# A change to a kernel

A Trainium2 kernel in raw Bass. Each change is traced through the code before it is run; then its result is given, and at the end why.

## The inputs

From the reference program:

~~~python
kernel_name = 'mk_cond_resid_d1_seqx_r4_d7d879'
_drawn_inputs = setup_inputs
def setup_inputs(seed: int=0):
    np.random.seed(seed)
    _w = jnp.asarray
    def _rec_inputs():
        import jax
        import jax.numpy as jnp
        _rk = jax.random.key(seed)
        x = -0.0005207 + 1.001 * jax.random.normal(jax.random.fold_in(_rk, 1), (16, 256, 256), jnp.float32)
        _lenS = 256 - jax.random.randint(jax.random.fold_in(_rk, 7), (16,), 0, max(1, 256 // 4) + 1, jnp.int32)
        _lenS2 = 256 - jax.random.randint(jax.random.fold_in(_rk, 8), (16,), 0, max(1, 256 // 4) + 1, jnp.int32)
        fside_Bx8_0 = jax.random.uniform(jax.random.fold_in(_rk, 11), (16, 8), jnp.float32, 0.0, 0.556406)
        condB_sharedgateprob = jax.random.uniform(jax.random.fold_in(_rk, 12), (16,), jnp.float32, 0.0, 0.794948)
        return (x, fside_Bx8_0, condB_sharedgateprob)
    x, fside_Bx8_0, condB_sharedgateprob = _rec_inputs()
    def _L0_cond_setup():
        import jax, jax.numpy as jnp
        import numpy as np
        E, B, S, D, F = (8, 2, 256, 256, 1024)
        key = jax.random.key(seed)
        ks = jax.random.split(key, 9)
        sc_d = 1.0 / np.sqrt(D)
        sc_f = 1.0 / np.sqrt(F)
        hidden_states = jax.random.normal(ks[0], (B, S, D), dtype=jnp.float32)
        gating_probs = jax.nn.softmax(jax.random.normal(ks[1], (B, E), dtype=jnp.float32), axis=-1)
        shared_gate_prob = jax.nn.sigmoid(jax.random.normal(ks[2], (B, 1), dtype=jnp.float32))
        Wg = jax.random.normal(ks[3], (E, D, F), dtype=jnp.float32) * sc_d
        Wu = jax.random.normal(ks[4], (E, D, F), dtype=jnp.float32) * sc_d
        Wd = jax.random.normal(ks[5], (E, F, D), dtype=jnp.float32) * sc_f
        Sg = jax.random.normal(ks[6], (D, F), dtype=jnp.float32) * sc_d
        Su = jax.random.normal(ks[7], (D, F), dtype=jnp.float32) * sc_d
        Sd = jax.random.normal(ks[8], (F, D), dtype=jnp.float32) * sc_f
        return {'hidden_states': hidden_states, 'gating_probs': gating_probs, 'shared_gate_prob': shared_gate_prob, 'Wg': Wg, 'Wu': Wu, 'Wd': Wd, 'Sg': Sg, 'Su': Su, 'Sd': Sd}
    _L0_cond_all = _L0_cond_setup()
    _L0_cond_in = {k: v for k, v in _L0_cond_all.items() if k in ('Wg', 'Wu', 'Wd', 'Sg', 'Su', 'Sd')}
    del _L0_cond_all
    return {'x': x, 'fside_Bx8_0': fside_Bx8_0, 'condB_sharedgateprob': condB_sharedgateprob, 'L0_cond_Wg': _L0_cond_in['Wg'], 'L0_cond_Wu': _L0_cond_in['Wu'], 'L0_cond_Wd': _L0_cond_in['Wd'], 'L0_cond_Sg': _L0_cond_in['Sg'], 'L0_cond_Su': _L0_cond_in['Su'], 'L0_cond_Sd': _L0_cond_in['Sd']}
def setup_inputs(seed=0):
    import zlib
    import numpy as np
    out = dict(_drawn_inputs(seed))
    spreads = {}
    factors = {}
    for name, (base, spread) in spreads.items():
        noise = np.random.default_rng([zlib.crc32(name.encode()), seed]).standard_normal(out[name].shape)
        drawn = base * np.exp(spread * noise) if base else spread * noise
        out[name] = jnp.asarray(drawn.astype(out[name].dtype))
    for name, factor in factors.items():
        out[name] = (out[name] * factor).astype(out[name].dtype)
    return out
~~~

## The kernel

This version passes the check below. Parts that the changes do not touch are left out, as marked.

~~~python
from contextlib import ExitStack
import concourse.bass as bass
from concourse import mybir
F32 = mybir.dt.float32
F32R = mybir.dt.float32r
ALU = mybir.AluOpType
ACT = mybir.ActivationFunctionType
P = 128
TOKENS = 512
P = 128
TOKENS = 512
SLOTS = 4
AHEAD = 2
D0, D1, A11, A12, S3, A22, S1, S2, S4 = range(9)
A21 = S3
# ... lines 16 to 19 left out
B11, T1, B21, T2, B22, T3, T4 = range(7)
X_FORMS = 7
X_SUM_AT = {2: T1, 4: T2, 6: T3, 8: T4}
X_HI_AT = {6: B11, 8: T1, 10: B21, 12: T2, 14: B22, 16: T3, 18: T4}
X_LO_AT = {10: B11, 12: T1, 14: B21, 16: T2, 18: B22, 20: T3, 22: T4}
X_EXPERTS = 3
U3_EXPERT = 3
OPENING_EXPERTS = 4
OPENING_DELAY = 8
HI_IN_UNIT = {7: 9}
# ... lines 30 to 36 stand in the diff
    TILES, _, DC, _ = xT.shape
    EXPERTS, CHUNKS, _, W_COLS = w.shape
    BATCH, ROUTED = probs.shape
    HALVES = BATCH // TILES
# ... lines 41 to 54 left out
    with ExitStack() as ctx:
        def sb(name, shape, dt=F32):
            return ctx.enter_context(nc.sbuf_tensor(name, shape, dt))
        def sem(name):
            return ctx.enter_context(nc.semaphore(name))
        acc = sb("acc", [P, TILES, DC, TOKENS])
        x_sum = sb("x_sum", [P, 4, TOKENS])
        x_hi = sb("x_hi", [P, 2, X_FORMS, TOKENS], F32R)
        x_lo = sb("x_lo", [P, 2, X_FORMS, TOKENS], F32R)
        tap_p5 = sb("tap_p5", [P, TOKENS])
        silu = sb("silu", [P, 2, TOKENS])
        u3_sum = sb("u3_sum", [P, 2, TOKENS])
        with ExitStack() as opening_only:
            def early(name, shape, dt=F32):
                return opening_only.enter_context(nc.sbuf_tensor(name, shape, dt))
# ... lines 70 to 115 left out
        def raw_of(s, first, last):
            return w_cols(w_raw, s, first, last)
        def hi_of(s, first, last):
            return w_cols(w_hi, s, first, last)
        def lo_of(s, first, last):
            return w_cols(w_lo, s, first, last)
        chain_ps = ctx.enter_context(nc.psum_tensor("chain_ps", [P, 2, TOKENS], F32))
        side_ps = ctx.enter_context(nc.psum_tensor("side_ps", [P, TOKENS], F32))
        p53_ps = ctx.enter_context(nc.psum_tensor("p53_ps", [P, TOKENS], F32))
        down_ps = ctx.enter_context(nc.psum_tensor("down_ps", [P, 2, DC, TOKENS], F32))
        q2_ps, q4_ps = down_ps[:, 0, 0, :], down_ps[:, 0, 1, :]
        q3_ps, q5_ps = down_ps[:, 1, 0, :], down_ps[:, 1, 1, :]
        x_loaded = [[sem(f"x_loaded{t}{c}") for c in range(DC)] for t in range(2)]
        pair_loaded = [sem(f"pair{g}_loaded") for g in range(1, GROUPS)]
        w_loaded = [sem(f"w_loaded{s}") for s in range(SLOTS)]
        d_loaded = [sem(f"d_loaded{s}") for s in range(SLOTS)]
# ... lines 132 to 139 left out
        w_hi_done = sem("w_hi_done")
        w_lo_done = sem("w_lo_done")
        d_sums = sem("d_sums")
        d_hi_done = sem("d_hi_done")
        d_lo_done = sem("d_lo_done")
        w0_sums = sem("w0_sums")
        w0_hi_done = sem("w0_hi_done")
# ... lines 147 to 152 stand in the diff
        p1_done = sem("p1_done")
        p2_done = sem("p2_done")
        p3_done = sem("p3_done")
        p4_done = sem("p4_done")
        p5_done = sem("p5_done")
        p6_done = sem("p6_done")
        p7_done = sem("p7_done")
# ... lines 160 to 163 left out
        p1_tapped = sem("p1_tapped")
        p5_tapped = sem("p5_tapped")
        u2_tapped = sem("u2_tapped")
        p1_seeded = sem("p1_seeded")
        silu_done = [sem(f"silu{t}_done") for t in range(2)]
        h_hi_done = [sem(f"h{t}_hi_done") for t in range(2)]
        form_hi = [sem(f"form{f}_hi") for f in range(X_FORMS)]
        form_lo = [sem(f"form{f}_lo") for f in range(X_FORMS)]
        h_summed = {f: sem(f"h_sum{f}") for f in (T1, T2, T3, T4)}
        gate0_done = sem("gate0_done")
        gate1_done = sem("gate1_done")
        u4_done = sem("u4_done")
        up1_done = sem("up1_done")
        h0_done = sem("h0_done")
        h1_done = sem("h1_done")
        h_lo_done = [sem(f"h{t}_lo_done") for t in range(2)]
# ... lines 180 to 189 left out
        def after(engine, signal, count):
            if not isinstance(count, int) or count > 0:
                engine.wait_ge(signal, count)
# ... lines 193 to 209 left out
        def _(sp):
# ... lines 211 to 223 left out
            def load_blocks(e, k):
                s = k % SLOTS
                sp.dma_start(raw_of(s, A11, A22), of(w, e, k)[:, 0:BLOCK_COLS]).then_inc(w_loaded[s], 16)
            def load_down(e, k):
                s = k % SLOTS
                sp.dma_start(raw_of(s, D0, D1), of(w, e, k)[:, BLOCK_COLS:]).then_inc(d_loaded[s], 16)
            def load_x(t, c):
                sp.dma_start(acc[:, t, c, :], xT[t, :, c, :]).then_inc(x_loaded[t][c], 16)
            def keep_gate(e, k):
                s = k % SLOTS
                for part, forms in enumerate((w_hi, w_lo)):
                    sp.dma_start(kept_of(kept_gate, e, k, part, 0, GATE_FORMS - 1), w_cols(forms, s, A11, S4).bitcast(F32)).then_inc(
                        kept_stored[s], 16
                    )
            def keep_down(e, k):
                s, j = k % SLOTS, k // 2
                first, last = (DA11, DA11) if k % 2 == 0 else (DA12, DA22)
                for part, forms in enumerate((w_hi, w_lo)):
                    sp.dma_start(
                        kept_of(kept_down, e, j, part, first, last), w_cols(forms, s, D0, D0 + last - first).bitcast(F32)
                    ).then_inc(kept_stored[s], 16)
            def keep_sums(e, j):
                for part, sums in enumerate((d_hi, d_lo)):
                    sp.dma_start(kept_of(kept_down, e, j, part, DS1, DS4), sums[:, j % 2].bitcast(F32)).then_inc(
                        sums_stored[j % 2], 16
                    )
# ... lines 250 to 267 stand in the diff
                load_blocks(0, 7)
                keep_gate(0, 2)
                keep_down(0, 2)
                sp.wait_ge(d_lo_done, 1)
# ... lines 272 to 279 left out
            def keep(e, k):
# ... lines 281 to 286 left out
                else:
                    sp.wait_ge(w_lo_done, n)
                keep_gate(e, k)
                keep_down(e, k)
                if isinstance(e, int) and e == EXPERTS - 1 and k == CHUNKS - 2:
                    for part, forms in enumerate((w_hi, w_lo)):
                        sp.dma_start(last_d21[:, part].bitcast(F32), w_cols(forms, s, D1, D1).bitcast(F32)).then_inc(
# ... lines 294 to 302 left out
            def fetch(g, e, k):
                sp.wait_ge(p4_done, group(g, e, k) - 3)
# ... lines 305 to 308 left out
            def first_fetches():
                sp.wait_ge(w_lo_done, PER - 1)
# ... lines 311 to 325 left out
            def store(g):
                for t in range(2):
# ... lines 328 to 333 left out
                    sp.dma_start(out[2 * g + t], acc[:, 2 * g + t]).then_inc(stored, 16)
            def store_block(t, c, signal, count):
                sp.wait_ge(signal, count)
                tile = 2 * (GROUPS - 1) + t
                sp.dma_start(out[tile, :, c, :], acc[:, tile, c, :]).then_inc(stored, 16)
# ... lines 339 to 389 left out
        def _(pool):
            def subtract(dst, a, b):
                return nc.gpsimd.tensor_tensor(dst, a, b, ALU.subtract)
            def weight_sums(n, s):
                def step(dst, a, b, op):
                    nc.gpsimd.tensor_tensor(raw_of(s, dst, dst), raw_of(s, a, a), raw_of(s, b, b), op).then_inc(w_sums, 1)
# ... lines 396 to 401 left out
            def down_sums(m, j):
# ... lines 403 to 405 left out
                subtract(s3, raw_of(a, D0, D0), raw_of(a, D1, D1)).then_inc(d_sums, 1)
                pool.wait_ge(d_sums, 4 * m + 1)
                subtract(s2, s1, raw_of(a, D0, D0)).then_inc(d_sums, 1)
                pool.wait_ge(d_sums, 4 * m + 3)
                subtract(s4, raw_of(b, D0, D0), s2).then_inc(d_sums, 1)
            def weight_lo(e, k):
                n, s = group(0, e, k), k % SLOTS
                pool.wait_ge(w_hi_done, 2 * n)
                if not isinstance(n, int) or n >= SLOTS:
                    pool.wait_ge(kept_stored[s], USE * (e * (CHUNKS // SLOTS) + k // SLOTS))
                subtract(lo_of(s, D0, S4), raw_of(s, D0, S4), hi_of(s, D0, S4).bitcast(F32)).then_inc(w_lo_done, 1)
            def down_lo(e, j):
# ... lines 418 to 421 left out
                subtract(d_lo[:, j % 2], d_raw[:, j % 2], d_hi[:, j % 2].bitcast(F32)).then_inc(d_lo_done, 1)
# ... lines 423 to 427 left out
            def x_form(g, form):
                x = [[acc[:, 2 * g + t, c, :] for t in range(2)] for c in range(DC)]
                if form == T1:
                    pool.wait_ge(pair_loaded[g - 1], 32)
                    pool.wait_ge(x_lo_done, X_FORMS * g)
                    subtract(x_sum[:, 0], x[0][1], x[0][0]).then_inc(x_sums, 1)
                elif form == T2:
                    pool.wait_ge(x_sums, 4 * g + 1)
                    subtract(x_sum[:, 1], x[1][1], x_sum[:, 0]).then_inc(x_sums, 1)
                elif form == T3:
                    subtract(x_sum[:, 2], x[1][1], x[0][1]).then_inc(x_sums, 1)
                elif form == T4:
                    pool.wait_ge(x_sums, 4 * g + 2)
                    subtract(x_sum[:, 3], x[1][0], x_sum[:, 1]).then_inc(x_sums, 1)
            def x_form_lo(g, form):
                pool.wait_ge(x_hi_done, X_FORMS * g + form + 1)
                subtract(x_lo[:, g % 2, form], x_source(g, form), x_hi[:, g % 2, form].bitcast(F32)).then_inc(x_lo_done, 1)
# ... lines 445 to 457 left out
            def pair_sums(e, k):
                n = group(0, e, k)
                uses = e * (CHUNKS // SLOTS) + k // SLOTS + 1
                pool.wait_ge(d_loaded[k % SLOTS], 16 * uses)
                pool.wait_ge(d_loaded[(k + 1) % SLOTS], 16 * uses)
# ... lines 463 to 474 left out
            def part_lo(s, first, last):
                return subtract(lo_of(s, first, last), raw_of(s, first, last), hi_of(s, first, last).bitcast(F32))
            def coefficients():
                pool.wait_ge(shared_loaded, 16)
                nc.gpsimd.tensor_scalar(routed_part[:], shared_sb[:], -1.0, 1.0, ALU.mult, ALU.add).then_inc(coef_steps, 1)
                nc.gpsimd.tensor_copy(coef[:, ROUTED * BATCH :], shared_sb[:]).then_inc(coef_steps, 1)
                pool.wait_ge(probs_loaded, 16)
                pool.wait_ge(coef_steps, 1)
                nc.gpsimd.tensor_tensor(
                    coef[:, 0 : ROUTED * BATCH].rearrange("p (e b) -> p e b", b=BATCH),
                    probs_sb[:].rearrange("p b e -> p e b"),
# ... lines 486 to 504 stand in the diff
                next_sums(0, 3)
                down_lo(0, 0)
                weight_lo(0, 4)
                pair_sums(0, 2)
# ... lines 509 to 520 left out
            def form_lo_of(form, q, count):
                pool.wait_ge(form_hi[form], count)
                subtract(h_forms[:, H_AT[form] + 1], h_full[form][:], h_forms[:, H_AT[form]].bitcast(F32)).then_inc(
                    form_lo[form], 1
                )
            def h_pair(g, e, j):
# ... lines 527 to 529 left out
                if started:
                    pool.wait_ge(h1_done, n)
                    pool.wait_ge(h_summed[T1], pc)
# ... lines 533 to 536 left out
                    subtract(h_t2[:], h_b1[:], h_t1[:]).then_inc(h_summed[T2], 1)
                    pool.wait_ge(h0_done, n)
                    pool.wait_ge(h_summed[T2], pc)
                    subtract(h_t4[:], h_b0[:], h_t2[:]).then_inc(h_summed[T4], 1)
                    subtract(h_t3[:], h_b1[:], h_a1[:]).then_inc(h_summed[T3], 1)
# ... lines 542 to 554 left out
                subtract(h_t1[:], h_a1[:], h_a0[:]).then_inc(h_summed[T1], 1)
# ... lines 556 to 558 left out
            def add_u3(g, t):
# ... lines 560 to 562 left out
                nc.gpsimd.tensor_tensor(a, u3_sum[:, g % 2], a, ALU.add).then_inc(u3_added, 1)
# ... lines 564 to 584 left out
            for t in range(2):
                a = acc[:, 2 * (GROUPS - 1) + t, 1, :]
                nc.gpsimd.tensor_tensor(a, u3_sum[:, (GROUPS - 1) % 2], a, ALU.add).then_inc(u3_added, 1)
        @block.tensor
        def _(pe):
            def product(bank, weights, moving, start, stop, goes_on=False):
                (w_high, w_low), (hi, lo) = weights, moving
                on = dict(skip_group_check=goes_on)
                nc.tensor.matmul(bank, w_high, hi, start=start, stop=False, **on)
                nc.tensor.matmul(bank, w_high, lo, start=False, stop=False, **on)
                return nc.tensor.matmul(bank, w_low, hi, start=False, stop=stop, **on)
            def made(s, form):
                return hi_of(s, form, form), lo_of(s, form, form)
            def two(slot, form):
                return slot[:, form * P : (form + 1) * P], slot[:, G_COLS + form * P : G_COLS + (form + 1) * P]
            def fetched(s, form):
# ... lines 601 to 610 stand in the diff
                )
            def first_w(part):
                pe.wait_ge(w0_lo_done, part + 1)
            def down0(k, start, stop, parts=range(DC), done=None):
                for c in parts:
                    last = product(
                        down_ps[:, 0, c, :], made(k % SLOTS, D0 + c), (h0_hi[:, k % 2], h0_lo[:, k % 2]), start, stop
                    )
                last.then_inc(down_done[0] if done is None else done, 1)
            def down1(k, start, stop, parts=range(DC), done=None):
                for c in parts:
                    last = product(down_ps[:, 1, c, :], made(k % SLOTS, D0 + c), (h1_hi[:], h1_lo[:]), start, stop)
# ... lines 623 to 689 stand in the diff
                down0((k - 2) % CHUNKS, start=isinstance(n, int) and n == 2, stop=False)
                p6_of(n, k)
                p2_of(n, k)
                p3_of(n, k)
# ... lines 694 to 700 stand in the diff
                1: ((0, CHUNKS - 2, 0), (0, CHUNKS - 2, 1)),
                6: ((1, CHUNKS - 1, 1),),
                4: ((1, CHUNKS - 1, 0),),
                2: ((0, CHUNKS - 1, 1), (0, CHUNKS - 1, 0)),
# ... lines 705 to 729 left out
            def last_down():
# ... lines 731 to 746 left out
                product(q3_ps, d12, h_b1_form, start=False, stop=True, goes_on=True).then_inc(q_done[3], 1)
                product(side_ps[:], d22, h_b1_form, start=False, stop=True, goes_on=True).then_inc(side_done, 1)
                h_b0_form = of_form(B21)
                product(q2_ps, d12, h_b0_form, start=False, stop=True, goes_on=True).then_inc(q_done[2], 1)
                product(q4_ps, d22, h_b0_form, start=False, stop=True, goes_on=True).then_inc(q_done[4], 1)
            def two_groups(g, e, j):
# ... lines 753 to 755 left out
                opening = first and g == 1
                before = pair_before(g, e, j)
                def down_step(number):
# ... lines 759 to 761 left out
                    for tile, k, c in OPENING_DOWN.get(number, ()):
                        if k < CHUNKS - 1:
                            pe.wait_ge(h_lo_done[0], PER - CHUNKS + k + 1)
                            down0(k, start=False, stop=False, parts=(c,), done=None if c == 1 else older_half_done)
                        elif tile == 0:
                            pe.wait_ge(h_lo_done[0], PER)
                            down0(k, start=False, stop=True, parts=(c,), done=last_half_done[0] if c == 1 else None)
                        else:
                            pe.wait_ge(h_lo_done[1], PER)
                            down1(k, start=False, stop=True, parts=(c,), done=last_half_done[1] if c == 1 else None)
                def p1(n, k):
                    uses = (g - 1) * (PER // SLOTS) + e * (CHUNKS // SLOTS) + k // SLOTS + 1
                    pe.wait_ge(gate_loaded[k % SLOTS], 16 * uses)
                    if opening and k == 0:
                        pe.wait_ge(h_lo_done[0], n - 1)
                    else:
                        pe.wait_ge(silu_done[0], n)
                    product(
                        chain_ps[:, k % 2, :], fetched(k % SLOTS, A11), x_of(g, B11, first and k == 0), start=True, stop=True
# ... lines 781 to 787 stand in the diff
                        p53_ps[:], fetched(k % SLOTS, S1), x_of(g, T1, first and k == 0), start=True, stop=True
                    ).then_inc(p5_done, 1)
                def p6(n, k):
                    pe.wait_ge(p1_seeded, n - PER + 1)
                    product(
                        chain_ps[:, k % 2, :], fetched(k % SLOTS, S2), x_of(g, T2, first and k == 0), start=False, stop=True, goes_on=True
                    ).then_inc(p6_done, 1)
                def p2(k):
                    product(
                        chain_ps[:, 1 - k % 2, :], fetched(k % SLOTS, A12), x_of(g, B21, first and k == 0), start=False, stop=True, goes_on=True
                    ).then_inc(p2_done, 1)
                def p7(n, k):
# ... lines 800 to 802 left out
                    ).then_inc(p7_done, 1)
                def p3(k):
                    product(
                        p53_ps[:], fetched(k % SLOTS, S4), x_of(g, B22, first and k == 0), start=False, stop=True, goes_on=True
                    ).then_inc(p3_done, 1)
# ... lines 808 to 844 left out
        def _(act):
            def weight_hi(e, k, part):
                n, s = group(0, e, k), k % SLOTS
                act.wait_ge(w_sums, 4 * n)
                act.wait_ge(d_loaded[s], 16 * (e * (CHUNKS // SLOTS) + k // SLOTS + 1))
                after(act, down_done[0], n - SLOTS + 1)
                if not isinstance(n, int) or n >= SLOTS:
                    act.wait_ge(kept_stored[s], USE * (e * (CHUNKS // SLOTS) + k // SLOTS))
                first, last = (D0, A22) if part == 0 else (S1, S4)
                nc.scalar.copy(hi_of(s, first, last), raw_of(s, first, last)).then_inc(w_hi_done, 1)
            def down_hi(e, j):
# ... lines 856 to 859 left out
                nc.scalar.copy(d_hi[:, j % 2], d_raw[:, j % 2]).then_inc(d_hi_done, 1)
            def ahead_of(e, k):
                return (e, k + AHEAD) if k + AHEAD < CHUNKS else (e + 1, k + AHEAD - CHUNKS)
            def x_form_hi(g, form):
                if form not in SUM_OF:
                    t, c = {B11: (0, 0), B21: (0, 1), B22: (1, 1)}[form]
                    full = acc[:, 2 * g + t, c, :]
                    if g == 0:
                        act.wait_ge(x_loaded[t][c], 16)
                    else:
                        act.wait_ge(pair_loaded[g - 1], 32)
                else:
                    src = SUM_OF[form]
                    full = x_sum[:, src] if g > 0 else down_ps[:, src // 2, src % 2, :]
                    act.wait_ge(x_sums, 4 * g + src + 1)
                after(act, p4_done, (g - 1) * PER)
                nc.scalar.copy(x_hi[:, g % 2, form], full).then_inc(x_hi_done, 1)
            def next_x(g, e, k, delay=0):
                at = e * CHUNKS + k - delay
                if g + 1 < GROUPS and isinstance(e, int) and at in X_HI_AT:
                    x_form_hi(g + 1, X_HI_AT[at])
            def h1_hi_of(n):
                act.wait_ge(h1_done, n + 1)
                after(act, down_done[1], n)
                nc.scalar.copy(h1_hi[:], side_ps[:]).then_inc(h_hi_done[1], 1)
            def h0_hi_of(n, k, full=None):
                act.wait_ge(h0_done, n + 1)
# ... lines 887 to 905 stand in the diff
                weight_hi(n // CHUNKS, n % CHUNKS, 0)
                weight_hi(n // CHUNKS, n % CHUNKS, 1)
            def unit(e, k):
                n = group(0, e, k)
                early = isinstance(n, int) and n < CHUNKS
# ... lines 911 to 939 left out
            def form_hi_of(form, number, ready, count, pc, full=None):
                act.wait_ge(ready, count)
                after(act, q_done[number], pc)
                nc.scalar.copy(h_forms[:, H_AT[form]], h_full[form][:] if full is None else full).then_inc(form_hi[form], 1)
            def silu1(n):
                act.wait_ge(p3_done, n + 1)
                nc.scalar.activation(p53_ps[:], p53_ps[:], ACT.Silu).then_inc(silu_done[1], 1)
            def two_groups(g, e, j):
                na, pc = group(g, e, 2 * j), pair(g, e, j)
# ... lines 949 to 955 stand in the diff
                    act.wait_ge(p2_done, n + 1)
                    act.wait_ge(h0_done, n)
                    nc.scalar.activation(silu[:, 0], chain_ps[:, 1 - k % 2, :], ACT.Silu).then_inc(silu_done[0], 1)
                if opening:
                    h1_hi_of(na - 1)
                else:
                    silu1(na - 1)
                    if isinstance(pc, int) and pc == 1:
# ... lines 964 to 984 left out
                form_hi_of(B11, 1, h0_done, nb, pc)
                form_hi_of(T1, 5, h_summed[T1], pc + 1, pc)
            act.wait_ge(warm_set, 1)
            nc.scalar.activation(warm[:], warm[:], ACT.Silu).then_inc(warmed, 1)
            def first_w_hi(first, last):
# ... lines 990 to 1034 stand in the diff
                for k in range(CHUNKS):
                    unit(e, k)
            with act.Fori(OPENING_EXPERTS, EXPERTS - 1) as e:
                for k in range(CHUNKS):
# ... lines 1039 to 1054 left out
        def _(dve):
# ... lines 1056 to 1067 left out
            def plus(dst, a, b):
                return nc.vector.tensor_tensor(dst, a, b, ALU.add)
            def minus(dst, a, b):
                return nc.vector.tensor_tensor(dst, a, b, ALU.subtract)
            def h0(g, e, k, n, dst=None):
                dve.wait_ge(p4_done, n + 1)
                dve.wait_ge(silu_done[0], n + 1)
                bank = chain_ps[:, k % 2, :]
# ... lines 1076 to 1086 stand in the diff
                after(dve, down_done[0], n - 1)
                full = chain_ps[:, k % 2, :] if full is None else full
                minus(h0_lo[:, k % 2], full, h0_hi[:, k % 2].bitcast(F32)).then_inc(h_lo_done[0], 1)
            def h1_lo_of(n):
                dve.wait_ge(h_hi_done[1], n + 1)
                after(dve, down_done[1], n)
# ... lines 1093 to 1110 stand in the diff
                    dve.wait_ge(last_half_done[t], 1)
                else:
                    dve.wait_ge(down_done[t], PER)
                a = acc[:, t, c, :]
                plus(a, down_ps[:, t, c, :], a).then_inc(added[t], 1)
            def unit(e, k):
                n = group(0, e, k)
                h1_lo_of(n - 1)
                h0(0, e if k > 0 else e - 1, (k - 1) % CHUNKS, n - 1)
                h0_lo_of(n - 1, k - 1)
                gate0(n)
                gate1(n)
# ... lines 1123 to 1130 stand in the diff
                plus(silu[:, 1], tap_p5[:], chain_ps[:, k % 2, :]).then_inc(up1_done, 1)
            def form_lo_of(form, count, full=None):
                dve.wait_ge(form_hi[form], count)
                full = h_full[form][:] if full is None else full
                minus(h_forms[:, H_AT[form] + 1], full, h_forms[:, H_AT[form]].bitcast(F32)).then_inc(form_lo[form], 1)
# ... lines 1136 to 1156 left out
            def two_groups(g, e, j):
# ... lines 1158 to 1162 left out
                opening = first and g == 1
# ... lines 1164 to 1191 left out
                if opening:
                    dve.wait_ge(w_lo_done, PER - 1)
                    dve.wait_ge(d_lo_done, PER_PAIRS)
                else:
                    dve.wait_ge(h_summed[T3], pc)
# ... lines 1197 to 1204 left out
                if second and g == 1:
                    add(1, 0)
                    add(0, 0)
                if second and g > 1:
                    finish_q(2, g - 1, [acc[:, 2 * (g - 1), 0, :]])
                    finish_q(3, g - 1, [acc[:, 2 * (g - 1) + 1, 0, :]])
                u4(nb, kb)
# ... lines 1212 to 1274 stand in the diff
                kb = CHUNKS - 1
                up0 = chain_ps[:, 1, :]
                a = [[acc[:, 2 * g + t, c, :] for c in range(DC)] for t in range(2)]
                form_lo_of(B11, count)
                up1(LAST, kb)
                h1(g, e, LAST, p53_ps[:])
                form_lo_of(T2, count, full=h_a1[:])
# ... lines 1282 to 1296 left out
                plus(a[1][1], side_ps[:], a[1][1]).then_inc(side_added, 1)
# ... lines 1298 to 1348 left out
~~~

## The check

Each version is built for the chip and then run in the instruction-level simulator with its race detector on. The run must end, and the outputs must be finite and agree with the reference within bounds. A version can fail by a data race, a semaphore race, a deadlock, NaN or inf, wrong values, a read of memory that it has not written, or a refusal by the build. The simulator fills memory that was never written with NaN and refuses most reads of bytes that still belong to an earlier tile.

## Change 1, to the kernel above

~~~diff
--- before.py
+++ after.py
@@ -30,7 +30,8 @@
 HI_BEHIND_UNIT = {1: 3, 2: 4, 3: 5, 4: 6, 5: 7, 6: 8}
 DOWN_HI_IN_UNIT = {2: 0, 5: 2, 6: 3, 7: 4}
 DOWN_HI_BEHIND_UNIT = {3: 1}
-FIRST_X_HI = (B11, T1, B21, B22, T2, T3, T4)
+FIRST_X = (B11, B21, B22, T1, T2, T3, T4)
+PLAIN = 1
 SUM_OF = {T1: 0, T2: 1, T3: 2, T4: 3}
 H_AT = {B11: 0, T1: 2, B22: 4, B21: 6, T2: 8, T3: 10, T4: 12}
 def moe_kernel(nc, xT, w, probs, shared_gate, out):
@@ -147,6 +148,9 @@
         w0_lo_done = sem("w0_lo_done")
         w1_hi_done = sem("w1_hi_done")
         w1_lo_done = sem("w1_lo_done")
+        w1_gate_lo_done = sem("w1_gate_lo_done")
+        b12_hi_done = sem("b12_hi_done")
+        b12_lo_done = sem("b12_lo_done")
         x_sums = sem("x_sums")
         x_hi_done = sem("x_hi_done")
         x_lo_done = sem("x_lo_done")
@@ -250,18 +254,19 @@
             def load_pair_tile(t):
                 sp.dma_start(acc[:, t], xT[t]).then_inc(pair_loaded[t // 2 - 1], 16)
             def first_keeps():
+                sp.wait_ge(w_lo_done, 1)
+                sp.wait_ge(w1_gate_lo_done, 1)
+                load_blocks(0, 5)
+                sp.wait_ge(w_lo_done, 2)
+                load_blocks(0, 6)
                 sp.wait_ge(w0_lo_done, 4)
                 load_blocks(0, 4)
-                sp.wait_ge(w_lo_done, 1)
-                load_blocks(0, 5)
                 keep_gate(0, 0)
-                keep_down(0, 0)
-                sp.wait_ge(w_lo_done, 2)
-                load_blocks(0, 6)
-                sp.wait_ge(w1_lo_done, 2)
+                sp.wait_ge(w1_lo_done, 1)
                 sp.wait_ge(d_sums, 4)
                 load_down(0, 4)
                 load_down(0, 5)
+                keep_down(0, 0)
                 keep_gate(0, 1)
                 keep_down(0, 1)
                 sp.wait_ge(w_lo_done, 3)
@@ -486,19 +491,29 @@
                     routed_part[:].unsqueeze(1).to_broadcast([P, ROUTED, BATCH]),
                     ALU.mult,
                 ).then_inc(coef_steps, 1)
+            def plain_chunk_sums():
+                def step(dst, a, b, op):
+                    nc.gpsimd.tensor_tensor(raw_of(0, dst, dst), raw_of(0, a, a), raw_of(0, b, b), op).then_inc(w0_sums, 1)
+                pool.wait_ge(w0_lo_done, 2)
+                step(S1, A21, A22, ALU.add)
+                step(S3, A11, A21, ALU.subtract)
+                pool.wait_ge(w0_sums, 1)
+                step(S2, S1, A11, ALU.subtract)
+                pool.wait_ge(w0_sums, 3)
+                step(S4, A12, S2, ALU.subtract)
             def first_chunks():
+                plain_chunk_sums()
                 next_sums(0, 0)
-                pool.wait_ge(w1_hi_done, 1)
-                part_lo(1, A11, A12).then_inc(w1_lo_done, 1)
+                coefficients()
                 pool.wait_ge(w_hi_done, 1)
                 part_lo(1, S3, S4).then_inc(w_lo_done, 1)
-                coefficients()
                 next_sums(0, 1)
                 next_sums(0, 2)
+                pool.wait_ge(w_hi_done, 2)
+                part_lo(2, D0, A22)
                 pool.wait_ge(w_hi_done, 3)
-                part_lo(2, D0, A22)
+                part_lo(2, S1, S4).then_inc(w_lo_done, 1)
                 pool.wait_ge(w_hi_done, 4)
-                part_lo(2, S1, S4).then_inc(w_lo_done, 1)
                 part_lo(1, D0, D1).then_inc(w1_lo_done, 1)
                 pair_sums(0, 0)
                 weight_lo(0, 3)
@@ -601,10 +616,10 @@
                 return two(gate_slot[s], form - A11)
             def x_of(g, form, first):
                 if first:
-                    pe.wait_ge(x_lo_done, X_FORMS * g + form + 1)
+                    pe.wait_ge(x_lo_done, X_FORMS * g + form + 1 if g > 0 else FIRST_X.index(form) + 1)
                 return x_hi[:, g % 2, form, :], x_lo[:, g % 2, form, :]
             def p4(g, k, n, first=False):
-                pe.wait_ge(up1_done, n + 1)
+                pe.wait_ge(up1_done, n + 1 - PLAIN)
                 weights = made(k % SLOTS, A22) if g == 0 else fetched(k % SLOTS, A22)
                 product(chain_ps[:, k % 2, :], weights, x_of(g, T4, first), start=False, stop=True, goes_on=True).then_inc(
                     p4_done, 1
@@ -623,67 +638,72 @@
                 last.then_inc(down_done[1] if done is None else done, 1)
             def p1_of(n, k):
                 s = k % SLOTS
-                opening = isinstance(n, int) and n == 0
-                if opening:
-                    first_w(0)
-                elif isinstance(n, int) and n == 1:
-                    pe.wait_ge(w1_lo_done, 1)
+                if isinstance(n, int) and n == 1:
+                    pe.wait_ge(w1_gate_lo_done, 1)
+                    pe.wait_ge(silu_done[0], 1)
                 else:
                     pe.wait_ge(w_lo_done, n)
-                after(pe, h_lo_done[0], n - 1)
-                product(chain_ps[:, k % 2, :], made(s, A11), x_of(0, B11, opening), start=True, stop=True).then_inc(p1_done, 1)
+                    pe.wait_ge(h_lo_done[0], n - 1)
+                product(chain_ps[:, k % 2, :], made(s, A11), x_of(0, B11, False), start=True, stop=True).then_inc(p1_done, 1)
             def p5_of(n, k):
-                opening = isinstance(n, int) and n == 0
-                after(pe, gate1_done, n)
+                opening = isinstance(n, int) and n == 1
                 if opening:
-                    first_w(1)
-                elif isinstance(n, int) and n == 1:
                     pe.wait_ge(w_lo_done, 1)
+                    pe.wait_ge(silu_done[1], 1)
+                else:
+                    pe.wait_ge(gate1_done, n - PLAIN)
                 product(p53_ps[:], made(k % SLOTS, S1), x_of(0, T1, opening), start=True, stop=True).then_inc(p5_done, 1)
             def p6_of(n, k):
-                pe.wait_ge(p1_tapped, n + 1)
-                opening = isinstance(n, int) and n == 0
+                pe.wait_ge(p1_tapped, n + 1 - PLAIN)
+                opening = isinstance(n, int) and n == 1
                 product(
                     chain_ps[:, k % 2, :], made(k % SLOTS, S2), x_of(0, T2, opening), start=False, stop=True, goes_on=True
                 ).then_inc(p6_done, 1)
             def p2_of(n, k):
-                after(pe, h_lo_done[1], n)
-                opening = isinstance(n, int) and n == 0
-                product(side_ps[:], made(k % SLOTS, A12), x_of(0, B21, opening), start=True, stop=True).then_inc(p2_done, 1)
+                pe.wait_ge(h_lo_done[1], n)
+                product(side_ps[:], made(k % SLOTS, A12), x_of(0, B21, False), start=True, stop=True).then_inc(p2_done, 1)
             def p3_of(n, k):
-                pe.wait_ge(p5_tapped, n + 1)
-                opening = isinstance(n, int) and n == 0
+                pe.wait_ge(p5_tapped, n + 1 - PLAIN)
                 product(
-                    p53_ps[:], made(k % SLOTS, S4), x_of(0, B22, opening), start=False, stop=True, goes_on=True
+                    p53_ps[:], made(k % SLOTS, S4), x_of(0, B22, False), start=False, stop=True, goes_on=True
                 ).then_inc(p3_done, 1)
             def p7_of(n, k):
-                pe.wait_ge(u2_tapped, n + 1)
-                opening = isinstance(n, int) and n == 0
-                if opening:
-                    first_w(2)
+                pe.wait_ge(u2_tapped, n + 1 - PLAIN)
+                opening = isinstance(n, int) and n == 1
                 product(
                     chain_ps[:, k % 2, :], made(k % SLOTS, S3), x_of(0, T3, opening), start=False, stop=True, goes_on=True
                 ).then_inc(p7_done, 1)
+            def plain_chunk():
+                gate0, up0, gate1, up1 = chain_ps[:, 1, :], chain_ps[:, 0, :], p53_ps[:], side_ps[:]
+                first_w(0)
+                b11 = x_of(0, B11, True)
+                product(gate0, made(0, A11), b11, start=True, stop=False)
+                first_w(1)
+                product(up0, made(0, A21), b11, start=True, stop=False)
+                pe.wait_ge(b12_lo_done, 1)
+                b12 = x_hi[:, 1, B11, :], x_lo[:, 1, B11, :]
+                product(gate1, made(0, A11), b12, start=True, stop=False)
+                product(up1, made(0, A21), b12, start=True, stop=False)
+                b22 = x_of(0, B22, True)
+                product(gate1, made(0, A12), b22, start=False, stop=True).then_inc(p3_done, 1)
+                product(up1, made(0, A22), b22, start=False, stop=True).then_inc(p7_done, 1)
+                b21 = x_of(0, B21, True)
+                product(gate0, made(0, A12), b21, start=False, stop=True).then_inc(p2_done, 1)
+                product(up0, made(0, A22), b21, start=False, stop=True).then_inc(p4_done, 1)
             def first_units():
-                p1_of(0, 0)
-                p5_of(0, 0)
-                p2_of(0, 0)
-                p6_of(0, 0)
-                p3_of(0, 0)
-                p7_of(0, 0)
+                plain_chunk()
                 p1_of(1, 1)
                 p5_of(1, 1)
-                p4(0, 0, 0, first=True)
                 p6_of(1, 1)
                 p3_of(1, 1)
                 p2_of(1, 1)
                 p7_of(1, 1)
                 pe.wait_ge(h_lo_done[1], 1)
-                first_w(3)
+                first_w(2)
                 down1(0, start=True, stop=False)
             def unit(e, k):
                 n = group(0, e, k)
-                p4(0, (k - 1) % CHUNKS, n - 1)
+                p4(0, (k - 1) % CHUNKS, n - 1, first=isinstance(n, int) and n == 2)
                 p1_of(n, k)
                 p5_of(n, k)
                 pe.wait_ge(h_lo_done[0], n - 1)
@@ -694,7 +714,7 @@
                 p7_of(n, k)
                 pe.wait_ge(h_lo_done[1], n)
                 if isinstance(n, int) and n == 2:
-                    pe.wait_ge(w1_lo_done, 2)
+                    pe.wait_ge(w1_lo_done, 1)
                 down1((k - 1) % CHUNKS, start=False, stop=False)
             Q_OF = {1: (DA11, B11), 2: (DA12, B21), 3: (DS4, B22), 4: (DA22, T4), 5: (DS1, T1), 6: (DS2, T2), 7: (DS3, T3)}
             OPENING_DOWN = {
@@ -781,7 +801,7 @@
                     ).then_inc(p1_done, 1)
                 def p5(n, k):
                     if opening and k == 0:
-                        pe.wait_ge(gate1_done, n)
+                        pe.wait_ge(gate1_done, n - PLAIN)
                     else:
                         pe.wait_ge(h1_done, n)
                     product(
@@ -887,19 +907,19 @@
                 after(act, down_done[0], n - 1)
                 nc.scalar.copy(h0_hi[:, k % 2], chain_ps[:, k % 2, :] if full is None else full).then_inc(h_hi_done[0], 1)
             def tap5(n):
-                act.wait_ge(p5_done, n + 1)
-                after(act, up1_done, n)
+                act.wait_ge(p5_done, n + 1 - PLAIN)
+                after(act, up1_done, n - PLAIN)
                 nc.scalar.copy(tap_p5[:], p53_ps[:]).then_inc(p5_tapped, 1)
             def tap1(n, k):
-                act.wait_ge(p1_done, n + 1)
-                after(act, gate0_done, n)
+                act.wait_ge(p1_done, n + 1 - PLAIN)
+                after(act, gate0_done, n - PLAIN)
                 nc.scalar.copy(tap_p1[:], chain_ps[:, k % 2, :]).then_inc(p1_tapped, 1)
             def tap_u2_of(n, k):
-                act.wait_ge(p6_done, n + 1)
-                after(act, gate1_done, n)
+                act.wait_ge(p6_done, n + 1 - PLAIN)
+                after(act, gate1_done, n - PLAIN)
                 nc.scalar.copy(tap_u2[:], chain_ps[:, k % 2, :]).then_inc(u2_tapped, 1)
             def silu_of(t, n):
-                act.wait_ge((gate0_done, gate1_done)[t], n + 1)
+                act.wait_ge((gate0_done, gate1_done)[t], n + 1 - PLAIN)
                 after(act, (h0_done, h1_done)[t], n)
                 nc.scalar.activation(silu[:, t], gate[:, t], ACT.Silu).then_inc(silu_done[t], 1)
             def both_hi(n):
@@ -949,7 +969,7 @@
                 nb = na + 1
                 opening = is_first(e, j) and g == 1
                 def seed(n, k):
-                    act.wait_ge(p1_done, n + 1)
+                    act.wait_ge(p1_done, n + 1 - PLAIN)
                     act.wait_ge(h0_done, n)
                     nc.scalar.copy(chain_ps[:, 1 - k % 2, :], chain_ps[:, k % 2, :]).then_inc(p1_seeded, 1)
                 def silu0(n, k):
@@ -990,45 +1010,42 @@
                 nc.scalar.copy(hi_of(0, first, last), raw_of(0, first, last)).then_inc(w0_hi_done, 1)
             def second_w_hi(first, last, signal):
                 nc.scalar.copy(hi_of(1, first, last), raw_of(1, first, last)).then_inc(signal, 1)
-            def first_unit():
+            def first_units():
                 x_form_hi(0, B11)
                 act.wait_ge(w_loaded[0], 16)
                 first_w_hi(A11, A12)
-                act.wait_ge(w0_sums, 4)
-                first_w_hi(S1, S4)
+                first_w_hi(A21, A22)
+                act.wait_ge(x_loaded[1][0], 16)
+                nc.scalar.copy(x_hi[:, 1, B11], acc[:, 1, 0, :]).then_inc(b12_hi_done, 1)
+                x_form_hi(0, B21)
+                x_form_hi(0, B22)
                 x_form_hi(0, T1)
-                x_form_hi(0, B21)
-                tap1(0, 0)
-                x_form_hi(0, B22)
                 act.wait_ge(w_loaded[1], 16)
                 second_w_hi(A11, A12, w1_hi_done)
                 x_form_hi(0, T2)
-                tap5(0)
                 x_form_hi(0, T3)
-                first_w_hi(S3, A22)
+                x_form_hi(0, T4)
+                act.wait_ge(d_loaded[0], 16)
+                first_w_hi(D0, D1)
                 act.wait_ge(w_sums, 4)
                 second_w_hi(S3, S4, w_hi_done)
-                tap_u2_of(0, 0)
-                x_form_hi(0, T4)
+                act.wait_ge(p3_done, 1)
+                nc.scalar.activation(silu[:, 1], p53_ps[:], ACT.Silu).then_inc(silu_done[1], 1)
+                act.wait_ge(p2_done, 1)
+                nc.scalar.activation(silu[:, 0], chain_ps[:, 1, :], ACT.Silu).then_inc(silu_done[0], 1)
+                h1_hi_of(0)
+                tap1(1, 1)
+                tap5(1)
+                weight_hi(0, 2, 0)
+                tap_u2_of(1, 1)
+                weight_hi(0, 2, 1)
+                h0_hi_of(0, 0)
                 act.wait_ge(d_loaded[1], 16)
                 second_w_hi(D0, D1, w_hi_done)
-                act.wait_ge(d_loaded[0], 16)
-                first_w_hi(D0, D1)
-                silu_of(0, 0)
-                silu_of(1, 0)
-            def second_unit():
-                tap1(1, 1)
-                tap5(1)
-                h1_hi_of(0)
-                weight_hi(0, 2, 0)
-                h0_hi_of(0, 0)
-                tap_u2_of(1, 1)
-                weight_hi(0, 2, 1)
                 silu_of(1, 1)
                 silu_of(0, 1)
                 both_hi(HI_BEHIND_UNIT[1])
-            first_unit()
-            second_unit()
+            first_units()
             for k in range(2, CHUNKS):
                 unit(0, k)
             for e in range(1, OPENING_EXPERTS):
@@ -1076,11 +1093,14 @@
                 weighed(bank if dst is None else dst, silu[:, 0], bank, g, e, 0, h0_done)
             def h1_made(e, n):
                 dve.wait_ge(silu_done[1], n + 1)
-                dve.wait_ge(up1_done, n + 1)
+                if isinstance(n, int) and n == 0:
+                    dve.wait_ge(p7_done, 1)
+                else:
+                    dve.wait_ge(up1_done, n + 1 - PLAIN)
                 weighed(side_ps[:], silu[:, 1], side_ps[:], 0, e, 1, h1_done)
             def h1(g, e, n, dst):
                 dve.wait_ge(silu_done[1], n + 1)
-                dve.wait_ge(up1_done, n + 1)
+                dve.wait_ge(up1_done, n + 1 - PLAIN)
                 weighed(dst, silu[:, 1], p53_ps[:], g, e, 1, h1_done)
             def h0_lo_of(n, k, full=None):
                 dve.wait_ge(h_hi_done[0], n + 1)
@@ -1093,18 +1113,18 @@
                 minus(h1_lo[:], side_ps[:], h1_hi[:].bitcast(F32)).then_inc(h_lo_done[1], 1)
             def gate0(n):
                 dve.wait_ge(p2_done, n + 1)
-                dve.wait_ge(p1_tapped, n + 1)
+                dve.wait_ge(p1_tapped, n + 1 - PLAIN)
                 after(dve, silu_done[0], n)
                 plus(gate[:, 0], tap_p1[:], side_ps[:]).then_inc(gate0_done, 1)
             def gate1(n):
                 dve.wait_ge(p3_done, n + 1)
-                dve.wait_ge(u2_tapped, n + 1)
+                dve.wait_ge(u2_tapped, n + 1 - PLAIN)
                 after(dve, silu_done[1], n)
                 plus(gate[:, 1], tap_u2[:], p53_ps[:]).then_inc(gate1_done, 1)
             def up1_made(n, k):
                 dve.wait_ge(p7_done, n + 1)
-                dve.wait_ge(p5_tapped, n + 1)
-                dve.wait_ge(gate0_done, n + 1)
+                dve.wait_ge(p5_tapped, n + 1 - PLAIN)
+                dve.wait_ge(gate0_done, n + 1 - PLAIN)
                 plus(side_ps[:], tap_p5[:], chain_ps[:, k % 2, :]).then_inc(up1_done, 1)
             def add(t, c):
                 if c == 1:
@@ -1123,8 +1143,8 @@
                 up1_made(n, k)
                 h1_made(e, n)
             def u4(n, k):
-                dve.wait_ge(p6_done, n + 1)
-                dve.wait_ge(p5_tapped, n + 1)
+                dve.wait_ge(p6_done, n + 1 - PLAIN)
+                dve.wait_ge(p5_tapped, n + 1 - PLAIN)
                 plus(p53_ps[:], tap_p5[:], chain_ps[:, k % 2, :]).then_inc(u4_done, 1)
             def up1(n, k):
                 dve.wait_ge(p7_done, n + 1)
@@ -1212,63 +1232,57 @@
                 if not opening:
                     form_lo_of(B21, pc)
                     tap(7, gp, pc - 1, is_first(ep, jp))
+            def w_lo_of(first, last, parts):
+                dve.wait_ge(w0_hi_done, parts)
+                minus(lo_of(0, first, last), raw_of(0, first, last), hi_of(0, first, last).bitcast(F32)).then_inc(
+                    w0_lo_done, 1
+                )
             def first_forms():
                 x = [[acc[:, t, c, :] for t in range(2)] for c in range(DC)]
                 sums = [down_ps[:, i // 2, i % 2, :] for i in range(4)]
                 full = {B11: x[0][0], T1: sums[0], B21: x[1][0], T2: sums[1], B22: x[1][1], T3: sums[2], T4: sums[3]}
                 def x_lo_of(form):
-                    dve.wait_ge(x_hi_done, FIRST_X_HI.index(form) + 1)
+                    dve.wait_ge(x_hi_done, FIRST_X.index(form) + 1)
                     minus(x_lo[:, 0, form], full[form], x_hi[:, 0, form].bitcast(F32)).then_inc(x_lo_done, 1)
-                def w_lo_of(first, last, parts):
-                    dve.wait_ge(w0_hi_done, parts)
-                    minus(lo_of(0, first, last), raw_of(0, first, last), hi_of(0, first, last).bitcast(F32)).then_inc(
-                        w0_lo_done, 1
-                    )
-                def w_sum(dst, a, b, op):
-                    nc.vector.tensor_tensor(raw_of(0, dst, dst), raw_of(0, a, a), raw_of(0, b, b), op).then_inc(w0_sums, 1)
                 def x_sum_of(i, a, b):
                     minus(sums[i], a, b).then_inc(x_sums, 1)
                 x_lo_of(B11)
                 w_lo_of(A11, A12, 1)
-                w_sum(S1, A21, A22, ALU.add)
-                w_sum(S3, A11, A21, ALU.subtract)
-                dve.wait_ge(w0_sums, 1)
-                w_sum(S2, S1, A11, ALU.subtract)
-                dve.wait_ge(w0_sums, 3)
-                w_sum(S4, A12, S2, ALU.subtract)
+                w_lo_of(A21, A22, 2)
+                dve.wait_ge(b12_hi_done, 1)
+                minus(x_lo[:, 1, B11], x[0][1], x_hi[:, 1, B11].bitcast(F32)).then_inc(b12_lo_done, 1)
                 dve.wait_ge(x_loaded[0][0], 16)
                 dve.wait_ge(x_loaded[1][0], 16)
                 x_sum_of(0, x[0][1], x[0][0])
-                w_lo_of(S1, S4, 2)
-                x_lo_of(T1)
                 x_lo_of(B21)
+                x_lo_of(B22)
                 dve.wait_ge(x_loaded[1][1], 16)
                 dve.wait_ge(x_sums, 1)
                 x_sum_of(1, x[1][1], sums[0])
+                x_sum_of(2, x[1][1], x[0][1])
                 dve.wait_ge(x_loaded[0][1], 16)
-                x_sum_of(2, x[1][1], x[0][1])
-                x_lo_of(T2)
-                x_lo_of(B22)
                 dve.wait_ge(x_sums, 2)
                 x_sum_of(3, x[1][0], sums[1])
-                w_lo_of(S3, A22, 3)
+                dve.wait_ge(w1_hi_done, 1)
+                minus(lo_of(1, A11, A12), raw_of(1, A11, A12), hi_of(1, A11, A12).bitcast(F32)).then_inc(w1_gate_lo_done, 1)
+                x_lo_of(T1)
+                x_lo_of(T2)
                 x_lo_of(T3)
-                gate0(0)
-                gate1(0)
-                x_lo_of(T4)
-                up1_made(0, 0)
-            def first_steps():
                 dve.wait_ge(coef_steps, 3)
                 h1_made(0, 0)
+                x_lo_of(T4)
+            def first_steps():
+                h1_lo_of(0)
                 h0(0, 0, 0, 0)
-                h1_lo_of(0)
-                dve.wait_ge(w0_hi_done, 4)
-                minus(lo_of(0, D0, D1), raw_of(0, D0, D1), hi_of(0, D0, D1).bitcast(F32)).then_inc(w0_lo_done, 1)
+                w_lo_of(D0, D1, 3)
                 gate1(1)
                 gate0(1)
                 up1_made(1, 1)
                 h0_lo_of(0, 0)
                 h1_made(0, 1)
+                dve.wait_ge(w0_sums, 4)
+                nc.vector.tensor_copy(hi_of(0, S3, S4), raw_of(0, S3, S4)).then_inc(w0_hi_done, 1)
+                w_lo_of(S3, S4, 4)
             def last_pair():
                 g, e, j = GROUPS - 1, EXPERTS - 1, PAIRS - 1
                 count = LAST_PAIR + 1
~~~

### Trace

1. The diff, hunk by hunk.
   - Constants: `FIRST_X` gives a new opening order, and `PLAIN = 1` is added.
   - Three new semaphores.
   - `first_keeps` is reordered on SP.
   - Pool gets `plain_chunk_sums` on slot 0, and `first_chunks` is reordered.
   - PE gets `plain_chunk`, which runs chunk 0 as eight products into chain_ps 0 and 1, p53_ps and side_ps. Counts on taps, gates and up1 drop by one.
   - ACT: the two opening units merge, and tap and silu counts drop by one.
   - DVE: `first_forms` and `first_steps` are rewritten, and the waits drop by one.

2. Are the eight products the right algebra? gate0 = A11·B11 + A12·B21, and gate1 = A11·b12 + A12·B22, with A21 and A22 in the same places for up0 and up1. b12 comes from `acc[:, 1, 0, :]`, tile 1 and half 0, which is B12. The four accumulators are separate 2 KiB banks. Each opens with `start=True`, so interleaving their groups clears no other group's bits.

3. Do the x counts match the order? ACT makes B11, B21, B22, T1, T2, T3, T4, and b12 has its own semaphore. DVE increments x_lo_done in the same order, which is `FIRST_X`. PE waits 1, 3 and 2 for B11, B22 and B21, then 4, 5, 6 for T1 to T3 in units of n=1, and 7 for T4 in `p4(0, 1, 1, first=True)`. All agree.

4. b12 borrows `x_hi[:, 1, B11]` and `x_lo[:, 1, B11]`. Can group 1 overwrite them early? ACT rewrites the hi half only after its own wait on p3_done 1. PE issues both b12 products before that matmul, and matmuls complete in program order. Pool's lo write follows that ACT write through x_hi_done.

5. Slot 0 weights: S3 shares A21's column. Pool's `step(S3, A11, A21, ...)` destroys raw A21, but it follows `pool.wait_ge(w0_lo_done, 2)`. That covers DVE's lo read and, through w0_hi_done 2, ACT's hi read. S2 and S4 wait for w0_sums 1 and 3.
   DVE later overwrites hi and lo from S3 to S4, A22 included. The PE readers finished before p3_done 2, which `gate1(1)` awaited. The range is complete, because w0_sums 4 is awaited before the copy.

6. Does w0_hi_done, now incremented by two engines, admit an ambiguous wait? ACT makes counts 1, 2 and 3 (A11–A12, A21–A22, D0–D1). DVE makes the fourth only after its own wait for 3. The waits for 2, 3 and 4 therefore each have one meaning. w0_lo_done is DVE alone: 3 is D0–D1, which `first_w(2)` needs, and 4 is the S forms.

7. w_hi_done has a new order: slot 1 S3–S4 is 1, chunk 2 part 0 is 2, part 1 is 3, and slot 1 D is 4. Pool waits 1, 2, 3, 4 before exactly those lo parts. Chunk 3 then needs `2 * n` = 6, and 4 + 2 = 6.
   w1_lo_done now has one increment, for D, and the waits in `first_keeps` and at n=2 ask for 1. Slot 1 A11–A12 has `w1_gate_lo_done`, awaited by PE and SP.

8. SP: does a reload hit live raw data? Chunk 5 into slot 1 waits for w_lo_done 1 and w1_gate_lo_done 1, covering every block reader. Chunk 6 waits for w_lo_done 2. Chunk 4 waits for w0_lo_done 4, after Pool's sums through w0_sums. `load_down(0, 4)` follows w0_lo_done 4 and d_sums 4, and slot 1's follows w1_lo_done 1. `keep_down(0, 0)` needs only D0, already ready.

9. Chunk 0 handshakes: p3, p7, p2 and p4 each reach 1. ACT silus p53_ps and chain_ps 1, and DVE multiplies side_ps after p7_done 1 and chain_ps 0 after p4_done 1. `h0(0, 0, 0, 0)` indeed uses bank 0, where up0 lies. PE's rewrites wait: chain_ps 1 for silu_done[0] 1, p53_ps for silu_done[1] 1, side_ps for h_lo_done[1] 1, and chain_ps 0 at n=2 for h_lo_done[0] 1.

10. Shifted counts. n=1: p1, p5 and p6 reach 1, the taps wait for 1, `gate1(1)` needs p3_done 2 and u2_tapped 1, and `p4` for n=1 needs up1_done 1. n=5: p5 needs gate1_done 4, the fourth increment, from chunk 4. At n=PER the opening p5 needs gate1_done PER−1, the total made; seed, u4, h1 and p4 use n, matching sums one short. Some two-group lines are left out and cannot be checked for an unshifted count.

11. A cycle? ACT stops at h1_done 1 before `tap1(1, 1)`. DVE reaches `h1_made(0, 0)` after T3's lo and coef_steps 3, neither needing chunk 1's taps. ACT's `weight_hi(0, 2, 0)` needs w_sums 8 from Pool, which waits for w_hi_done 1, already made. DVE's `gate1(1)` needs tap u2, which ACT reaches next. SP's late chunk 4 load depends on DVE's first steps, which need no reload. No cycle closes.

12. down_ps holds the x sums. `down1(0, start=True)` waits for h_lo_done[1] 1, which DVE makes after `x_lo_of(T4)`, the last reader. down0 starts at n=2, later still.

13. Reads of one bank: formerly `x_lo_of(T1)` stood before `x_sum_of(1, ...)`, placing ACT's T1 copy first. Now DVE reads `sums[0]` for the second sum while ACT may read the same bank for T1, with no wait between them. The same holds for `sums[1]` between T2's copy and `x_sum_of(3, ...)`. The Trainium skill's PSUM page says two engines reading one bank and quadrant at once also collide on silicon. Both accesses only read, so values in the simulator stay right. No printed line shows whether the detector counts read pairs. This stays an open risk.

14. Operands: Pool touches SBUF only, and each DVE instruction takes at most one PSUM input, except none in the new lines. `weighed` keeps its form, and the DVE copy to an F32R hi form is followed by a lo computed from that same hi.

15. Weighing: data, counts and progress close on the printed lines. The riskiest new access is DVE's overwrite of slot 0's hi A21/A22, closed by `gate1(1)` waiting p3_done 2. The remaining doubt is the unordered pair of bank reads in step 13, which would show as B. The forecast is a pass, held with reserve.

Verdict before the run: it passes the check (chance of passing: 64 in 100).

### Result

The version failed with a data race.

~~~text
PsumBankConflict: PSUM bank conflict (core 0): DVE READ(down_ps) and the earlier Activation READ(down_ps) both use PSUM bank 4, partitions 0-31, and nothing orders them: the earlier instruction is Activation instruction #8 and engine DVE is only synchronized with Activation instructions through #7.
Prior Instruction I-6494 : ACT TensorCopy wait:S[x_sums]>=1 out=[dt.float32r@x_hi_set+512:[[7168, 128], [1, 512]]] in=[dt.float32@down_ps_set:[[2048, 128], [1, 512]]]  update:S[x_hi_done]++1
Current Instruction I-10379 : DVE TensorTensor wait:S[x_sums]>=1 out=[dt.float32@down_ps_set+512:[[2048, 128], [1, 512]]] in=[dt.float32@acc_set+1536:[[8192, 128], [1, 512]], dt.float32@down_ps_set:[[2048, 128], [1, 512]]] op=AluOpType.subtract  update:S[x_sums]++1
~~~

## Trying a fix

Step 13 found it: Activation's `x_form_hi(0, T1)` and DVE's `x_sum_of(1, ...)` wait only for `x_sums` 1, then both read bank 4. The second sum needs `x_hi_done` 4; the like pair on `sums[1]` needs 5 before `x_sum_of(3, ...)`.

~~~diff
--- before.py
+++ after.py
@@ -1259,8 +1259,10 @@
                 dve.wait_ge(x_loaded[1][1], 16)
                 dve.wait_ge(x_sums, 1)
+                dve.wait_ge(x_hi_done, FIRST_X.index(T1) + 1)
                 x_sum_of(1, x[1][1], sums[0])
                 x_sum_of(2, x[1][1], x[0][1])
                 dve.wait_ge(x_loaded[0][1], 16)
                 dve.wait_ge(x_sums, 2)
+                dve.wait_ge(x_hi_done, FIRST_X.index(T2) + 1)
                 x_sum_of(3, x[1][0], sums[1])
                 dve.wait_ge(w1_hi_done, 1)
~~~

`FIRST_X` gives counts 4 and 5, so each DVE read of a sum's bank follows the Activation copy from it. T1's copy needs only the first sum and T2's only the second, and slot 1's copy needs only its load, so no cycle appears. No count or space total moves. Left-out lines in the two-group phase could still hold a second fault, but the printed counts agree, so a pass is more likely. Chance of passing: 77 in 100.

The patched version passed the check.

The run confirms that the patched version passes; it was not run on a chip. The two waits cure the fault: each DVE read of a sum's bank now follows the Activation copy from it. They give up the overlap of the T1 and T2 copies with DVE's second and fourth sums. The second wait was not tested alone, but the printed lines show the same unordered pair on `sums[1]`. No other printed place needs mending.

## Why change 1 failed

The deciding rule is in the message and in the Trainium skill's PSUM page: two engines on one bank and quadrant collide, reads against reads included.

Before the change, `x_lo_of(T1)` stood ahead of `x_sum_of(1, ...)` and `x_lo_of(T2)` ahead of `x_sum_of(3, ...)`, and each waited for its ACT copy.

By that page a chip is harmed whenever the accesses overlap: PSUM_COLLISION, and colliding readers mostly get wrong data. Not run on a chip.

The trace in hindsight. Step 13 found the exact pair, the lost `x_lo_of(T1)` and the page's rule that two readers collide, then left it an open risk on the ground that "Both accesses only read, so values in the simulator stay right". That tests values, while the check given names a race detector. Step 15 repeated the error by weighing a missing order as a "remaining doubt". It also wrongly called DVE's overwrite of slot 0's hi A21/A22 "the riskiest new access": waits order that overwrite, while nothing ordered the bank reads.

The printed code and the page were enough to find the collision. Step 13 was right that no printed line showed whether the detector counts read pairs; the message settles that it does.

The second pair named in step 13, on `sums[1]`, was also real in the failing code by the same rule. The message names only the first pair; the patched version has neither.

To carry over. When steps of two engines that access the same quadrant of one PSUM bank are reordered, check that completion waits, direct or through a chain, still order them, even if both only read; moving a step away also moves the wait inside it.
